# A change to a kernel

A Trainium2 kernel in raw Bass. Each change is traced through the code before it is run; then its result is given, and at the end why.

## The inputs

From the reference program:

~~~python
kernel_name = 'mk_decoder_postln_d2_seqx_r8_0da58d'
~~~

The reference program's inputs, by name, type and shape:

~~~text
x: float32 [8, 128, 256]
ctx_2048: float32 [8, 128, 256]
itok_BxS_0_1023: int32 [8, 128]
pos_BxS2: int32 [8, 128]
itok_BxS_4096_4607: int32 [8, 128]
L0_attn_freqs_cis: float32 [256, 32]
L0_attn_Wq: float32 [256, 3072]
L0_attn_Wkv_a: float32 [256, 128]
L0_attn_kv_gamma: float32 [64]
L0_attn_kv_beta: float32 [64]
L0_attn_Wkv_b: float32 [64, 4096]
L0_attn_Wout: float32 [2048, 256]
L0_xattn_W_kvc: float32 [256, 64]
L0_xattn_W_dq: float32 [256, 96]
L0_xattn_W_uq: float32 [96, 2048]
L0_xattn_W_qr: float32 [96, 1024]
L0_xattn_W_uk: float32 [64, 2048]
L0_xattn_W_kr: float32 [64, 64]
L0_xattn_W_uv: float32 [64, 2048]
L0_xattn_W_o: float32 [2048, 256]
L0_ffn_norm_w: float32 [256]
L0_ffn_gate_w: float32 [16, 256]
L0_ffn_gate_b: float32 [16]
L0_ffn_w1: float32 [16, 512, 256]
L0_ffn_b1: float32 [16, 512]
L0_ffn_w2: float32 [16, 256, 256]
L0_ffn_b2: float32 [16, 256]
L1_attn_W_in: float32 [256, 1024]
L1_attn_conv_w: float32 [512, 1, 3]
L1_attn_conv_b: float32 [512]
L1_attn_W_x: float32 [512, 160]
L1_attn_W_dt: float32 [128, 512]
L1_attn_b_dt: float32 [512]
L1_attn_A_log: float32 [512, 16]
L1_attn_D: float32 [512]
L1_attn_W_out: float32 [512, 256]
L1_xattn_Wq: float32 [2048, 256]
L1_xattn_Wk: float32 [512, 256]
L1_xattn_Wv: float32 [512, 256]
L1_xattn_Wo: float32 [256, 2048]
L1_xattn_q_norm_w: float32 [128]
L1_xattn_k_norm_w: float32 [128]
L1_ffn_SU_ug: float32 [256]
L1_ffn_SU_dp: float32 [1024]
L1_ffn_Wscale_ug: float32 [2048]
L1_ffn_Wscale_dp: float32 [256]
L1_ffn_W_up: float32 [1024, 256]
L1_ffn_W_gate: float32 [1024, 256]
L1_ffn_W_down: float32 [256, 1024]
~~~

## The kernel

This version passes the check below. Parts that the changes do not touch are left out, as marked.

~~~python
from contextlib import ExitStack
import concourse.bass as bass
from concourse import mybir
F32 = mybir.dt.float32
I32 = mybir.dt.int32
ALU = mybir.AluOpType
ACT = mybir.ActivationFunctionType
AX_X = mybir.AxisListType.X
P = 128
NB = 8
D = 256
KD = D // P
NT = NB * P
NH = 16
HG = 4
NG = NH // HG
RK = 64
RR = 64
DH = 128
QC = 96
# ... lines 21 to 23 left out
MD = DI // P
NS = 16
DTR = 128
KVH = 4
FF = 1024
NF = FF // P
LN_EPS = 1e-5
RMS_EPS = 1e-6
CHUNK = 512
# ... lines 33 to 41 left out
GROUPS = NB * NG
ATTEND = dict(xt=NB + 1, q=GROUPS + 1, tq=GROUPS, sc=GROUPS, tp=GROUPS, pv=GROUPS, to=GROUPS, y=NB, xs=NB + 1,
              qabs=GROUPS + 1, qt=GROUPS, exp=GROUPS, ot=GROUPS, rs=2 * NB, u=GROUPS + 1, rope=GROUPS + 1, max=GROUPS,
              pt=GROUPS, on=GROUPS, ln=NB, lna=NB, xb=NB + 1, band=GROUPS)
# ... lines 46 to 51 left out
def physical(name):
    st, _, n = name.partition("_")
# ... lines 54 to 58 left out
def at(name, n):
    st, _, short = name.partition("_")
    order = SHARED.get(st, st)
    return n + CREDIT + sum(EVENTS[x].get(short, 0) for x in order[:order.index(st)])
def build(nc, a, out):
    ctx = ExitStack()
    with ctx:
        sems = {}
        def sem(name):
            name = physical(name)
            if name not in sems:
                sems[name] = ctx.enter_context(nc.semaphore(name))
            return sems[name]
# ... lines 72 to 75 left out
        ident, hadamard, key_ids = consts[:, 0:P], consts[:, P:2 * P], consts[:, 2 * P:3 * P]
        small = sb("small", [P, 2256])
        angles = sb("angles", [P, 32 + 2 * NB * 64])
        cosines = sb("cosines", [P, 32 + 2 * NB * 64])
        sines = sb("sines", [P, 32 + 2 * NB * 64])
        area = sb("area", [P, 42760])
        area_f, area_0 = area[:, 0:10240], area[:, 10240:16640]
        area_g, area_1, area_2 = area[:, 16640:24320], area[:, 24320:28800], area[:, 28800:42760]
        PS = ctx.enter_context(nc.psum_tensor("PS", [P, 8, 512], F32))
        def place(area, start, *shape):
            n = 1
            for k in shape:
                n *= k
            v = area[:, start:start + n]
            if len(shape) == 2:
                v = v.rearrange("p (a b) -> p a b", a=shape[0])
            if len(shape) == 3:
                v = v.rearrange("p (a b c) -> p a b c", a=shape[0], b=shape[1])
            return v
        def bank(i, *shape):
            v = PS[:, i, :]
            n = 1
            for k in shape:
                n *= k
            v = PS[:, i, 0:n]
            if len(shape) == 2:
                v = v.rearrange("p (a b) -> p a b", a=shape[0])
            if len(shape) == 3:
                v = v.rearrange("p (a b c) -> p a b c", a=shape[0], b=shape[1])
            return v
# ... lines 106 to 138 left out
        ssm_cols = little(MD, 24)
# ... lines 140 to 153 left out
        wdq = place(area_1, 2048, KD, QC)
# ... lines 155 to 157 left out
        xs = place(area_2, 0, KD, P)
        q_tok = place(area_2, 256, 2, HG * DH)
# ... lines 160 to 163 left out
        o_norm = place(area_2, 4864, 2 * HG * RK // 2)
        oT = place(area_2, 5376, NH // 2, P)
        keyT = [place(area_2, 6400, NB, P), place(area_2, 7424, NB, P)]
        val = [place(area_2, 8448, NB, RK + 1), place(area_2, 8968, NB, RK + 1)]
        qcT = place(area_2, 9488, P)
# ... lines 169 to 171 left out
        x_now = place(area_2, 11920, D)
# ... lines 173 to 205 left out
        u_c = place(area_2, 2048, MD, CHUNK)
        dt = place(area_2, 4096, MD, CHUNK)
        dtu = place(area_2, 6144, MD, CHUNK)
        yg = place(area_2, 8192, MD, CHUNK)
# ... lines 210 to 221 stand in the diff
        wo1 = place(area_f, 6144, NH, D)
# ... lines 223 to 225 left out
        xs1 = place(area_e, 0, KD, P)
# ... lines 227 to 233 left out
        squares = probT1
# ... lines 235 to 240 stand in the diff
        z1 = place(angles, 768, D)
        fly = place(angles, 0, 2, NF, FF // P * 4)
        w_ug = place(area_0, 0, KD, 2 * FF)
        w_down = place(area_0, 2 * 2 * FF, NF, D)
# ... lines 245 to 253 left out
        OWNED = {
            "A": L0_OWNED,
            "B": L0_OWNED,
            "C": {"pe": "tt lg gt gb ha hb y", "act": "r tT gT gl e rs", "dve": "t up lin act acc lgs g x ln v2"},
# ... lines 258 to 265 stand in the diff
            for st in OWNED:
                for n in OWNED[st].get(who, "").split():
                    if physical(f"{st}_{n}") != f"{st}_{n}":
                        continue
                    eng.sem_inc(sem(f"{st}_{n}"), CREDIT)
# ... lines 271 to 273 left out
        def _(sp):
# ... lines 275 to 334 left out
        class Stage:
# ... lines 336 to 341 left out
            def s(self, n):
                return sem(f"{self.name}_{n}")
        stages = [Stage("A", 0, float((DH + RR) ** -0.5)), Stage("B", 1, float((DH + RR) ** -0.5))]
        @block.tensor
        def _(pe):
            start_counts(pe, "pe")
            mm = nc.tensor.matmul
            tr = nc.tensor.transpose
            def keys_values(st):
                if st.x:
                    pe.wait_ge(sem("d_ctx"), 64)
                    pe.wait_ge(sem("A_kvr"), at("A_kvr", 2))
                    for c in range(NC_):
# ... lines 355 to 361 stand in the diff
                               start=k == 0, stop=k == KD - 1)
                    pe.wait_ge(st.s("kvc"), at(st.name + "_kvc", 1))
                    for b in range(NB):
                        ins = mm(bank(b // 4, 4, DH)[:, b % 4, RK:DH], kv_cT[0:RK, b * P:(b + 1) * P], wkr[0:RK, :],
# ... lines 366 to 379 left out
            def fold(st, n0):
# ... lines 381 to 396 left out
                for jj in range(NH // 4):
                    if n >= 2:
                        pe.wait_ge(sem("fold_ev"), n - 1)
                    for j in range(2):
                        for h in range(2):
                            ins = mm(bank(4 + n % 2, 2, D)[RK * h:RK * h + RK, j, :], up_v[:, 4 * jj + 2 * j + h, :],
                                     w_o[:, 4 * jj + 2 * j + h, :], start=True, stop=True)
                    ins.then_inc(s, 1)
                    n += 1
# ... lines 406 to 425 stand in the diff
                    pe.wait_ge(s("qabs"), at(st.name + "_qabs", n))
                    if st.x:
                        ins = mm(bank(0, HG, DH), qcT[0:QC, :], wqx[0:QC, HG * g:HG * g + HG, :], start=True, stop=True)
                    else:
                        for k in range(KD):
# ... lines 431 to 441 stand in the diff
                    pe.wait_ge(s("max"), at(st.name + "_max", n - 1))
                    if not st.x:
                        pe.wait_ge(s("exp"), at(st.name + "_exp", n - 1))
# ... lines 445 to 447 left out
                    ins.then_inc(s("sc"), 1)
                def turn_p(n, g):
                    pe.wait_ge(s("exp"), at(st.name + "_exp", n + 1))
                    pe.wait_ge(s("pt"), at(st.name + "_pt", n))
                    for j in range(HG):
                        ins = tr(bank(4, HG, P)[:, j, :], prob[:, g % 2, j * P:(j + 1) * P], ident)
                    ins.then_inc(s("tp"), 1)
                def mix(n, b):
                    pe.wait_ge(s("pt"), at(st.name + "_pt", n + 1))
                    pe.wait_ge(s("on"), at(st.name + "_on", n))
                    for j in range(HG):
                        ins = mm(bank(5, HG, RK + 1)[:, j, :], probT[:, j * P:(j + 1) * P], st.val[:, b, :],
                                 start=True, stop=True)
# ... lines 461 to 507 stand in the diff
                    sequence(b)
# ... lines 509 to 595 left out
            with pe.Fori(0, NC_) as c:
# ... lines 597 to 619 left out
                def replicate(s):
                    pe.wait_ge(sem("D_b"), at("D_b", NS * c + s - 1))
                    pe.wait_ge(sem("D_hc"), at("D_hc", (NS * c + s - 1) * MD))
                    mm(PS[:, 4 + s % 2, :], ident[0:2 * NS, s:s + 1].broadcast_to([2 * NS, P]), bcT[0:2 * NS, :],
                       start=True, stop=True)
                    mm(PS[:, 6 + s % 2, :], ident[0:2 * NS, NS + s:NS + s + 1].broadcast_to([2 * NS, P]),
                       bcT[0:2 * NS, :], start=True, stop=True).then_inc(sem("D_rep"), 1)
# ... lines 627 to 637 stand in the diff
                    for k in range(MD):
                        ins = mm(bank(t // 2, 2, D)[:, t % 2, :], yg[:, k, t * P:(t + 1) * P], w_ssm[:, k, :],
# ... lines 640 to 672 left out
                turn_keys(b - 1)
# ... lines 674 to 687 stand in the diff
                ins.then_inc(sem("E_q"), 1)
# ... lines 689 to 716 left out
            def turn_p1(n, g):
                pe.wait_ge(sem("E_exp"), at("E_exp", n + 1))
                pe.wait_ge(sem("E_pt"), at("E_pt", n))
                for half in range(2):
                    for j in range(HG):
                        ins = tr(bank(4 + half, HG, P)[:, j, :],
                                 probs1[:, g % 2, j * 256 + half * P:j * 256 + (half + 1) * P], ident)
                ins.then_inc(sem("E_tp"), 1)
# ... lines 725 to 731 stand in the diff
            def sequence1(b, first=False, last=False):
                for g in range(NG):
# ... lines 734 to 749 stand in the diff
                            pe.wait_ge(sem("E_on"), at("E_on", n - 1))
                            for j in range(HG):
                                ins = tr(bank(1, HG, P)[:, j, :], o_norm1[:, j * DH:(j + 1) * DH], ident)
                            ins.then_inc(sem("E_to"), 1)
                        else:
# ... lines 755 to 760 stand in the diff
            pe.wait_ge(sem("K_vc"), at("K_vc", 2 * NB))
            turn_x1(0)
            queries1(0, 0, 0)
            sequence1(0, first=True)
            with pe.Fori(1, NB) as b:
# ... lines 766 to 772 stand in the diff
                for q in range(4):
                    ins = mm(PS[:, 4 * i + q, :], hadamard, src[:, q * 512:(q + 1) * 512], start=True, stop=True)
# ... lines 775 to 789 left out
            with pe.Fori(0, NC_) as c:
# ... lines 791 to 798 left out
                pe.wait_ge(sem("F_hid"), at("F_hid", NF * c + NF))
# ... lines 800 to 806 left out
        def _(act):
            start_counts(act, "act")
            nc.scalar.preload_act_table_set("natural_log_exp_and_others")
# ... lines 810 to 816 stand in the diff
                                   ACT.Copy).then_inc(s("kve"), 1)
                else:
# ... lines 819 to 821 left out
                    act.activation(rstd8, rstd8, ACT.Exp, scale=-0.5).then_inc(s("kvrs"), 1)
                    act.wait_ge(s("kvn"), at(st.name + "_kvn", 1))
                    act.activation(k_tok[:, :, 0:RK], st.val[:, :, 0:RK], ACT.Copy).then_inc(s("kve"), 1)
                act.wait_ge(s("kvt"), at(st.name + "_kvt", 1))
                act.activation(st.keyT.rearrange("p b k -> p (b k)"), PS[:, 2:4, :].rearrange("p c k -> p (c k)"),
                               ACT.Copy).then_inc(s("kvc"), 1)
            def fold(st, n0):
                n = n0
                rows = [(0, QC)] if st.x else [(0, P), (P, P)]
                for i, (r0, nr) in enumerate(rows):
                    for hh in range(2):
                        act.wait_ge(sem("fold_mm"), n + 1)
                        dst = wqx[0:QC, 8 * hh:8 * hh + 8, 0:RK] if st.x else wq0[:, i, 8 * hh:8 * hh + 8, 0:RK]
                        act.activation(dst, bank(4 + n % 2, 8, RK)[0:nr], ACT.Copy).then_inc(sem("fold_ev"), 1)
# ... lines 836 to 842 left out
            def attend(st):
# ... lines 844 to 856 stand in the diff
                    act.activation(q_tok[:, slot % 2, :], PS[:, 0, :], ACT.Copy).then_inc(s("qabs"), 1)
                def copy_q(n, g):
                    act.wait_ge(s("tq"), at(st.name + "_tq", n + 1))
                    act.wait_ge(s("sc"), at(st.name + "_sc", n - 1))
                    act.activation(qT[:, g % 2, :], PS[:, 1, :], ACT.Copy).then_inc(s("qt"), 1)
                def softmax(n, g):
                    act.wait_ge(s("max"), at(st.name + "_max", n + 1))
                    act.wait_ge(s("tp"), at(st.name + "_tp", n - 1))
                    src = masked[:, g % 2, :] if st.x else PS[:, 2 + g % 2, :]
                    for j in range(HG):
                        ins = act.activation(prob[:, g % 2, j * P:(j + 1) * P], src[:, j * P:(j + 1) * P], ACT.Exp,
                                             bias=negmax[:, g % 2, j:j + 1], scale=st.scale)
                    ins.then_inc(s("exp"), 1)
                def copy_o(n, g):
# ... lines 871 to 877 stand in the diff
                    act.wait_ge(s("ln"), at(st.name + "_ln", b))
                    act.activation(rstd, mv[:, 1:2], ACT.Ln, bias=eps_ln[:, 0:1]).then_inc(s("rs"), 1)
                    act.wait_ge(s("rs"), at(st.name + "_rs", 2 * b + 1))
                    act.activation(rstd, rstd, ACT.Exp, scale=-0.5).then_inc(s("rs"), 1)
# ... lines 882 to 884 left out
                def sequence(b, first=False, last=False):
                    for g in range(NG):
                        n = NG * b + g
                        if not last:
                            copy_q(n, g)
# ... lines 890 to 906 stand in the diff
                    sequence(b)
# ... lines 908 to 911 left out
            act.activation(cosines[:, :], cosines[:, :], ACT.Sin).then_inc(sem("trig"), 1)
# ... lines 913 to 918 left out
            act.activation(ssm_cols[:, :, 6:22], ssm_cols[:, :, 6:22], ACT.Exp).then_inc(sem("A_log"), 1)
# ... lines 920 to 960 left out
            with act.Fori(0, NC_) as c:
                nc.scalar.preload_act_table(ACT.Silu)
                for m in range(MD):
                    act.wait_ge(sem("D_xp"), at("D_xp", MD * c + m + 1))
                    act.activation(u_c[:, m, :], PS[:, m, :], ACT.Identity, bias=ssm_cols[:, m, 3:4],
                                   scale=ssm_cols[:, m, 1:2]).then_inc(sem("D_c1"), 1)
# ... lines 967 to 975 left out
                act.activation(dt_in, PS[:, 4, :], ACT.Copy).then_inc(sem("D_ev"), 1)
                act.activation(bcT[0:2 * NS, :], PS[0:2 * NS, 5, :], ACT.Copy).then_inc(sem("D_ev"), 1)
# ... lines 978 to 981 left out
                act.activation(sp_tmp, sp_tmp, ACT.Exp, scale=-1.0).then_inc(sem("D_sp"), 1)
                act.wait_ge(sem("D_sp"), at("D_sp", 3 * c + 2))
                act.activation(sp_tmp, sp_tmp, ACT.Ln, bias=one[:, 0:1]).then_inc(sem("D_sp"), 1)
                def copy_b(s):
                    act.wait_ge(sem("D_rep"), at("D_rep", NS * c + s + 1))
                    act.wait_ge(sem("D_dbu"), at("D_dbu", (NS * c + s - 1) * MD))
                    act.activation(b_rep[:, s % 2, :], PS[:, 4 + s % 2, :], ACT.Copy).then_inc(sem("D_b"), 1)
# ... lines 989 to 1000 stand in the diff
                act.wait_ge(sem("D_rs"), at("D_rs", 2 * c + 1))
                act.activation(rstd4, rstd4, ACT.Exp, scale=-0.5).then_inc(sem("D_rs"), 1)
            def keys_act(b):
                act.wait_ge(sem("K_kv" if False else "K_v"), at("K_kv" if False else "K_v", 2 * b))
                act.activation(cs1, ctxT[:, :, bass.ds(b * P, P)], ACT.Copy).then_inc(sem("K_cs"), 1)
# ... lines 1006 to 1008 left out
                for half in range(2):
# ... lines 1010 to 1014 left out
                    act.activation(val1[:, b, half, :], PS[:, 2 + half, :], ACT.Copy).then_inc(sem("K_vc"), 1)
                for half in range(2):
# ... lines 1017 to 1022 left out
                    act.activation(rms[:, half, :], rms[:, half, :], ACT.Exp, scale=-0.5).then_inc(sem("K_rs"), 1)
# ... lines 1024 to 1031 left out
            act.wait_ge(sem("D_ln"), at("D_ln", NB))
            keys_act(0)
            with act.Fori(1, NB) as b:
                keys_act(b)
                copy_keys(b - 1)
# ... lines 1037 to 1045 stand in the diff
                act.activation(q_tok1[:, slot, :], PS[:, 0, :], ACT.Copy).then_inc(sem("E_qabs"), 1)
            def inv_rms(n, slot):
# ... lines 1048 to 1052 left out
                act.activation(rms[:, slot, :], rms[:, slot, :], ACT.Exp, scale=-0.5).then_inc(sem("E_rq"), 1)
            def copy_q1(n, g):
                act.wait_ge(sem("E_tq"), at("E_tq", n + 1))
                act.wait_ge(sem("E_sc"), at("E_sc", n - 1))
                act.activation(qT1[:, g % 2, :], PS[:, 1, :], ACT.Copy).then_inc(sem("E_qt"), 1)
# ... lines 1058 to 1067 left out
            def copy_o1(n, g, done):
# ... lines 1069 to 1071 left out
                act.activation(oT1[:, HG * g:HG * g + HG, :], bank(1, HG, P), ACT.Copy).then_inc(sem("E_ot"), 1)
            def inv_std1(b):
# ... lines 1074 to 1077 left out
                act.activation(rstd, rstd, ACT.Exp, scale=-0.5).then_inc(sem("E_rs"), 1)
            def sequence1(b, first=False, last=False):
                for g in range(NG):
                    n = NG * b + g
                    if not last:
                        copy_q1(n, g)
# ... lines 1084 to 1090 stand in the diff
                        copy_o1(n - 2, (g - 2) % NG, b if g >= 2 else b - 1)
                    if not last:
# ... lines 1093 to 1102 left out
            for i in range(KD):
                act.wait_ge(sem("F_fold"), at("F_fold", i + 1 if i == 0 else 2))
                for q in range(4):
                    act.activation(w_ug[:, 1 - i, q * 512:(q + 1) * 512], PS[:, 4 * i + q, :], ACT.Copy,
                                   scale=signs16[:, i:i + 1]).then_inc(sem("F_fu"), 1)
# ... lines 1108 to 1125 left out
        def _(pool):
# ... lines 1127 to 1130 left out
            def fetch_x(st, b, ready):
# ... lines 1132 to 1135 left out
                pool.tensor_copy(x_now, X[:, b, :]).then_inc(sem(f"{st}_xb"), 1)
# ... lines 1137 to 1143 left out
            with pool.Fori(0, NC_) as c:
                pool.wait_ge(sem("D_dtu"), at("D_dtu", 2 * c + 1))
                for s in range(NS):
                    for m in range(MD):
# ... lines 1148 to 1155 stand in the diff
            def rotation(dst, i, b, row):
                for kind, (table, w) in enumerate(((cosines, qk_w), (sines, qk_signed))):
                    ins = pool.tensor_tensor(halves(dst[:, kind, :]),
                                             trig(table, i)[:, b, :].unsqueeze(1).broadcast_to([P, 2, 64]),
                                             halves(w[:, row, :]), ALU.mult)
# ... lines 1161 to 1167 stand in the diff
                pool.wait_ge(sem("K_u"), at("K_u", 2 * b))
                pool.wait_ge(sem("K_tab"), at("K_tab", b))
                pool.sem_inc(sem("pool_go"), 1)
                for i in range(2):
                    ins = rotation(rope_kt[:, i, :, :], i, b, 1)
                ins.then_inc(sem("K_tab"), 1)
            def fetch_x1(b, ready=True):
# ... lines 1175 to 1180 stand in the diff
                pool.wait_ge(sem("E_sq"), at("E_sq", n))
                pool.tensor_tensor(q_sq, q_tok1[:, slot, :], q_tok1[:, slot, :], ALU.mult).then_inc(sem("E_sq"), 1)
            def tables_q(b):
                pool.wait_ge(sem("E_u"), at("E_u", NG * b))
                pool.wait_ge(sem("E_tab"), at("E_tab", b))
                pool.sem_inc(sem("pool_go"), 1)
                rotation(rope_qt, 1, b % NB if isinstance(b, int) else b, 0).then_inc(sem("E_tab"), 1)
            def butterflies(b):
# ... lines 1189 to 1192 left out
                pool.sem_inc(sem("pool_go"), 1)
# ... lines 1194 to 1196 left out
                for step in range(3):
                    src, dst = buf[step], buf[step + 1]
                    if step > 0:
                        pool.wait_ge(sem("fly_step"), 4 * b + 1 + step)
                        pool.sem_inc(sem("pool_go"), 1)
# ... lines 1202 to 1209 left out
                pool.sem_inc(sem("E_fly"), 1)
            def sequence1(b):
# ... lines 1212 to 1217 stand in the diff
                butterflies(b)
# ... lines 1219 to 1223 left out
            pool.wait_ge(sem("K_kt"), at("K_kt", 2 * NB))
# ... lines 1225 to 1236 stand in the diff
            butterflies(NB - 1)
        @block.vector
        def _(dve):
# ... lines 1240 to 1245 left out
            tt, ts = dve.tensor_tensor, dve.tensor_scalar
# ... lines 1247 to 1320 left out
            def attend(st):
# ... lines 1322 to 1324 left out
                def rotate(n, slot):
                    q = place_q(slot)[:, :, RK:]
                    u = rope_u[:, slot % 2, :].rearrange("p (h d) -> p h d", h=HG)
                    w = rope_v[:, slot % 2, :].rearrange("p (h d) -> p h d", h=HG)
                    dve.wait_ge(s("qabs"), at(st.name + "_qabs", n + 1))
                    tt(u, q, cc, ALU.mult)
                    tt(w, q, sn, ALU.mult).then_inc(s("u"), 1)
                    dve.wait_ge(s("u"), at(st.name + "_u", n + 1))
                    v4 = lambda t: t.rearrange("p h (i f) -> p h i f", i=2)
                    tt(v4(place_q(slot)[:, :, RK:]), v4(u), v4(w)[:, :, ::-1, :], ALU.add).then_inc(s("rope"), 1)
# ... lines 1335 to 1349 left out
                    dve.tensor_copy(probT, PS[:, 4, :]).then_inc(s("pt"), 1)
                def normalise(n):
# ... lines 1352 to 1356 left out
                    tt(o_norm.rearrange("p (h d) -> p h d", h=HG), o[:, :, 0:RK],
                       rinv[:, 0, :].unsqueeze(2).broadcast_to([P, HG, RK]), ALU.mult).then_inc(s("on"), 1)
                def residual(b):
                    dve.wait_ge(s("y"), at(st.name + "_y", b + 1))
                    tt(z, X[:, b, :], PS[:, 7, 0:D], ALU.add).then_inc(s("lna"), 1)
                    dve.wait_ge(s("lna"), at(st.name + "_lna", b + 1))
# ... lines 1363 to 1366 left out
                def layernorm(b):
                    dve.wait_ge(s("v"), at(st.name + "_v", V_BASE[st.name] + 2 * b + 2))
                    dve.wait_ge(s("rs"), at(st.name + "_rs", 2 * b + 2))
                    ts(X[:, b, :], z, mv[:, 0:1], rstd[:, 0:1], ALU.subtract, ALU.mult).then_inc(s("ln"), 1)
# ... lines 1371 to 1384 stand in the diff
                            residual(b - 1)
                        if g == 3 and not first:
                            layernorm(b - 1)
                rotate(0, 0)
# ... lines 1389 to 1490 left out
            with dve.Fori(0, NC_) as c:
# ... lines 1492 to 1509 left out
                tt(dtu, dt, u_c, ALU.mult).then_inc(sem("D_dtu"), 1)
                dve.wait_ge(sem("D_dtu"), at("D_dtu", 2 * c + 1))
                dve.memset(dt.rearrange("p m (b t) -> p m b t", b=4)[:, :, :, 0], 1e37).then_inc(sem("D_dtu"), 1)
                for s in range(NS):
                    for m in range(MD):
# ... lines 1515 to 1528 stand in the diff
                    ins = dve.scalar_tensor_tensor(yg[:, m, :], u_c[:, m, :], ssm_cols[:, m, 5:6], PS[:, m, :],
# ... lines 1530 to 1532 left out
                tt(yg, yg, sz, ALU.mult).then_inc(sem("D_yg"), 1)
                residual4("D", c, 0)
            dve.wait_ge(sem("D_ln"), at("D_ln", NB))
            heads = lambda t: t.rearrange("p (h d) -> p h d", h=HG)
            swapped = lambda t: t.rearrange("p (h i f) -> p h i f", h=HG, i=2)
            def keys_dve(b):
                for half in range(2):
# ... lines 1540 to 1544 left out
                    tab = rope_kt[:, half, :, :]
# ... lines 1546 to 1564 left out
            def rotate1(n, slot):
                if slot == 0:
                    dve.wait_ge(sem("E_tab"), at("E_tab", n_seq[0] + 1))
                dve.wait_ge(sem("E_qabs"), at("E_qabs", n + 1))
                dve.wait_ge(sem("E_rope"), at("E_rope", n))
                tt(heads(rope_u1), heads(q_tok1[:, slot, :]), rope_qt[:, 0, :].unsqueeze(1).broadcast_to([P, HG, DH]), ALU.mult)
                tt(heads(rope_v1), heads(q_tok1[:, slot, :]), rope_qt[:, 1, :].unsqueeze(1).broadcast_to([P, HG, DH]), ALU.mult)\
                    .then_inc(sem("E_u"), 1)
                dve.wait_ge(sem("E_sq"), at("E_sq", n + 1))
                dve.wait_ge(sem("E_rq"), at("E_rq", 2 * n - 2))
                dve.tensor_reduce(sumsq[:, slot, :], heads(q_sq), AX_X, ALU.add).then_inc(sem("E_ss"), 1)
                dve.wait_ge(sem("E_u"), at("E_u", n + 1))
                tt(swapped(q_tok1[:, slot, :]), swapped(rope_u1), swapped(rope_v1)[:, :, ::-1, :], ALU.add)\
                    .then_inc(sem("E_rope"), 1)
# ... lines 1579 to 1597 left out
            def residual1(b):
                dve.wait_ge(sem("E_y"), at("E_y", b + 1))
                tt(z1, X[:, b, :], PS[:, 7, 0:D], ALU.add).then_inc(sem("E_lna"), 1)
                dve.wait_ge(sem("E_lna"), at("E_lna", b + 1))
# ... lines 1602 to 1609 left out
            n_seq = [0]
            def sequence1(b, first=False, last=False):
# ... lines 1612 to 1626 stand in the diff
                        residual1(b - 1)
# ... lines 1628 to 1724 left out
~~~

## The check

Each version is built for the chip and then run in the instruction-level simulator with its race detector on. The run must end, and the outputs must be finite and agree with the reference within bounds. A version can fail by a data race, a semaphore race, a deadlock, NaN or inf, wrong values, a read of memory that it has not written, or a refusal by the build. The simulator fills memory that was never written with NaN and refuses most reads of bytes that still belong to an earlier tile. The race detector takes semaphore waits and drains, with what follows from them, as order. Queue order serves between TensorE's matmuls and transposes, except in the row-tile case below; on another engine it does not order a compute instruction's write after an earlier compute instruction's read, whatever the distance. It also counts as data races, when nothing orders them, two engines on one PSUM bank and 32-partition quadrant, reads included; two matmuls from different row tiles of one tiling mode into one bank and quadrant; and two Pool instructions in which different Q7 cores both read or both write the same 16 partitions, the cores being counted from each operand's start partition. A wait on an engine's compute instruction covers its earlier compute instructions. Most reads of SBUF or PSUM bytes last written under another tensor's name are refused, padding included.

## Change 1, to the kernel above

~~~diff
--- before.py
+++ after.py
@@ -210,12 +210,12 @@
         sp_tmp = place(area_2, 8192, MD, CHUNK)
         bcT = place(area_2, 10240, CHUNK)
         dt_in = place(area_2, 10752, CHUNK)
-        decay = place(area_2, 11264, 2, CHUNK)
-        z4 = place(area_2, 12288, 4, D)
-        drive = place(area_1, 0, 2, CHUNK)
-        state = place(area_1, 1024, 2, CHUNK)
-        read_out = place(area_1, 2048, 2, CHUNK)
-        b_rep = place(area_1, 3072, 2, CHUNK)
+        decay = place(area_2, 11264, 4, CHUNK)
+        z4 = place(area_1, 0, 4, D)
+        drive = place(area_1, 0, 4, CHUNK)
+        state = place(area_1, 2048, 4, CHUNK)
+        read_out = place(area_2, 8192, 4, CHUNK)
+        b_rep = place(area_g, 6272, 2, CHUNK)
         wq1 = place(area_f, 0, KD, NH * DH)
         wk1 = place(area_f, 4096, KD, KVH * DH)
         wv1 = place(area_f, 5120, KD, KVH * DH)
@@ -235,6 +235,7 @@
         o_norm1 = place(area_e, 6656, HG * DH)
         oT1 = place(area_e, 7168, NH, P)
         cs1 = place(area_e, 7168, KD, P)
+        xs_next = cosines[:, 544:800]
         q_sq = place(area_e, 9216, HG * DH)
         rope_kt = place(angles, 0, 2, 2, DH)
         rope_qt = place(angles, 512, 2, DH)
@@ -258,8 +259,8 @@
             "D": {"pe": "xt xp zp bc dtp rep y o", "act": "xT c1 u sz ev sp b da rs",
                   "dve": "cv v dt dtu rd h hc yg ln m st", "pool": "dbu"},
             "K": {"pe": "xt k v kt", "act": "xs cs sq vc rs tc", "dve": "u ss kx kr", "pool": "xb tab"},
-            "E": {"pe": "xt q tq sc tp pv to y", "act": "xs qabs qt exp ot rs rq",
-                  "dve": "u rope ss nm max pt rc on lna v ln", "pool": "xb tab sq fly"},
+            "E": {"pe": "xt q tq sc tp pv to y", "act": "xa qabs qt exp ot rs rq",
+                  "dve": "u rope ss nm max pt rc on lna v ln", "pool": "xb tab sq fly xsp"},
             "F": {"pe": "fold fd xt g up o", "act": "fu xT sg rs", "dve": "fe hid m st ln"},
         }
         def start_counts(eng, who):
@@ -355,7 +356,7 @@
                         for k in range(KD):
                             ins = mm(PS[0:RK, 4 + c, :], wkvc[:, k, :], ctxT[:, k, c * CHUNK:(c + 1) * CHUNK],
                                      start=k == 0, stop=k == KD - 1)
-                    ins.then_inc(st.s("qc"), 1)
+                    ins.then_inc(sem("kvcT"), 1)
                     for b in range(NB):
                         for k in range(KD):
                             mm(bank(b // 4, 4, DH)[:, b % 4, 0:RK], ctxT[:, k, b * P:(b + 1) * P], wkvc[:, k, :],
@@ -406,20 +407,19 @@
                 return n
             def attend(st):
                 s = st.s
-                def turn_x(b, prologue=False):
+                def turn_x(b):
                     pe.wait_ge(s("xb"), at(st.name + "_xb", b + 1))
                     pe.wait_ge(s("xs"), at(st.name + "_xs", b))
-                    pe.wait_ge(s("lna"), at(st.name + "_lna", b - 1))
+                    if st.x:
+                        pe.wait_ge(s("qcs"), at(st.name + "_qcs", b))
                     for k in range(KD):
-                        ins = tr(PS[:, 7, 256 + k * P:256 + (k + 1) * P], x_now[:, k * P:(k + 1) * P], ident)
+                        ins = tr(PS[:, 6, k * P:(k + 1) * P], x_now[:, k * P:(k + 1) * P], ident)
                     ins.then_inc(s("xt"), 1)
-                    if st.x:
-                        pe.wait_ge(s("xs"), at(st.name + "_xs", b + 1))
-                        if not prologue:
-                            pe.wait_ge(s("ot"), at(st.name + "_ot", NG * b - 3))
-                        for k in range(KD):
-                            ins = mm(PS[0:QC, 6, 256:256 + P], wdq[:, k, :], xs[:, k, :], start=k == 0, stop=k == KD - 1)
-                        ins.then_inc(s("qc"), 1)
+                def compress(b):
+                    pe.wait_ge(s("xs"), at(st.name + "_xs", b + 1))
+                    for k in range(KD):
+                        ins = mm(PS[0:QC, 6, 256:256 + P], wdq[:, k, :], xs[:, k, :], start=k == 0, stop=k == KD - 1)
+                    ins.then_inc(s("qc"), 1)
                 def queries(n, b, g):
                     if g == 0:
                         pe.wait_ge(s("qcs" if st.x else "xs"), at(st.name + "_" + ("qcs" if st.x else "xs"), b + 1))
@@ -431,11 +431,11 @@
                             ins = mm(bank(0, HG, DH), xs[:, k, :], wq0[:, k, HG * g:HG * g + HG, :],
                                      start=k == 0, stop=k == KD - 1)
                     ins.then_inc(s("q"), 1)
-                def turn_q(n):
+                def turn_q(n, g):
                     pe.wait_ge(s("rope"), at(st.name + "_rope", n + 1))
-                    pe.wait_ge(s("qt"), at(st.name + "_qt", n))
+                    pe.wait_ge(s("ot"), at(st.name + "_ot", n - 2))
                     for j in range(HG):
-                        ins = tr(bank(1, HG, P)[:, j, :], q_tok[:, (g_of(n)) % 2, j * DH:(j + 1) * DH], ident)
+                        ins = tr(bank(1, HG, P)[:, j, :], q_tok[:, g % 2, j * DH:(j + 1) * DH], ident)
                     ins.then_inc(s("tq"), 1)
                 def scores(n, b, g):
                     pe.wait_ge(s("qt"), at(st.name + "_qt", n + 1))
@@ -461,47 +461,41 @@
                     ins.then_inc(s("pv"), 1)
                 def turn_o(n):
                     pe.wait_ge(s("on"), at(st.name + "_on", n + 1))
-                    pe.wait_ge(s("ot"), at(st.name + "_ot", n))
-                    if st.x and g_now[0] == 3 and last_now[0] is False:
-                        pe.wait_ge(s("qcs"), at(st.name + "_qcs", b_now[0] + 2))
                     for j in range(HG // 2):
-                        ins = tr(PS[:, 6, j * P:(j + 1) * P], o_norm[:, j * P:(j + 1) * P], ident)
+                        ins = tr(PS[:, 1, j * P:(j + 1) * P], o_norm[:, j * P:(j + 1) * P], ident)
                     ins.then_inc(s("to"), 1)
                 def project(b):
                     pe.wait_ge(s("ot"), at(st.name + "_ot", NG * b + NG))
                     pe.wait_ge(s("lna"), at(st.name + "_lna", b))
-                    pe.wait_ge(s("xs"), at(st.name + "_xs", b + 2))
                     for c in range(NH // 2):
                         ins = mm(PS[:, 7, 0:D], oT[:, c, :], st.wo[:, c, :], start=c == 0, stop=c == NH // 2 - 1)
                     ins.then_inc(s("y"), 1)
                 def sequence(b, first=False, last=False):
-                    b_now[0], last_now[0] = b, last
                     for g in range(NG):
                         n = NG * b + g
-                        g_now[0] = g
                         if not last:
-                            turn_q(n)
-                            if g < NG - 1:
-                                queries(n + 1, b, g + 1)
-                            else:
-                                turn_x(b + 1)
+                            turn_q(n, g)
+                            queries(n + 1, b + (g + 1) // NG, (g + 1) % NG)
                         if not (first and g < 2) and not (last and g > 1):
                             mix(n - 2, b if g >= 2 else b - 1)
                         if not last:
                             scores(n, b, g)
-                            if g == NG - 1:
-                                queries(n + 1, b + 1, 0)
+                            if g == 2 and st.x:
+                                compress(b + 1)
                         if not (first and g < 2) and not (last and g > 1):
+                            pe.wait_ge(s("qt"), at(st.name + "_qt", GROUPS if last else n + 1))
+                            pe.wait_ge(s("ot"), at(st.name + "_ot", n - 2))
                             turn_o(n - 2)
                         if not (first and g < 1) and not (last and g > 0):
                             turn_p(n - 1, g + 1)
+                        if g == 1 and not last:
+                            turn_x(b + 1)
                         if g == 2 and not first:
                             project(b - 1)
-                g_now, b_now, last_now = [0], [0], [False]
-                def g_of(n):
-                    return g_now[0]
                 pe.wait_ge(s("kvc"), at(st.name + "_kvc", 2))
-                turn_x(0, prologue=True)
+                turn_x(0)
+                if st.x:
+                    compress(0)
                 queries(0, 0, 0)
                 sequence(0, first=True)
                 with pe.Fori(1, NB) as b:
@@ -627,11 +621,11 @@
                 pe.wait_ge(sem("D_v"), at("D_v", c + 1))
                 replicate(0)
                 for s in range(NS):
-                    if s < NS - 1:
-                        replicate(s + 1)
                     for m in range(MD):
+                        if m == 1 and s < NS - 1:
+                            replicate(s + 1)
                         pe.wait_ge(sem("D_hc"), at("D_hc", (NS * c + s) * MD + m + 1))
-                        mm(PS[:, m, :], ident, read_out[:, m % 2, :], start=s == 0, stop=s == NS - 1)\
+                        mm(PS[:, m, :], ident, read_out[:, m, :], start=s == 0, stop=s == NS - 1)\
                             .then_inc(sem("D_y"), 1)
                 pe.wait_ge(sem("D_yg"), at("D_yg", c + 1))
                 for t in range(4):
@@ -674,14 +668,14 @@
             turn_keys(NB - 1)
             def turn_x1(b):
                 pe.wait_ge(sem("E_xb"), at("E_xb", b + 1))
-                pe.wait_ge(sem("E_xs"), at("E_xs", b))
+                pe.wait_ge(sem("E_xa"), at("E_xa", b))
                 pe.wait_ge(sem("E_lna"), at("E_lna", b - 1))
                 for k in range(KD):
                     ins = tr(PS[:, 7, 256 + k * P:256 + (k + 1) * P], x_now1[:, k * P:(k + 1) * P], ident)
                 ins.then_inc(sem("E_xt"), 1)
             def queries1(n, b, g):
                 if g == 0:
-                    pe.wait_ge(sem("E_xs"), at("E_xs", b + 1))
+                    pe.wait_ge(sem("E_xsp"), at("E_xsp", b + 1))
                 pe.wait_ge(sem("E_qabs"), at("E_qabs", n))
                 for k in range(KD):
                     ins = mm(PS[:, 0, :], xs1[:, k, :], wq1[:, k, g * 512:(g + 1) * 512], start=k == 0, stop=k == KD - 1)
@@ -725,7 +719,7 @@
             def project1(b):
                 pe.wait_ge(sem("E_ot"), at("E_ot", NG * b + NG))
                 pe.wait_ge(sem("E_lna"), at("E_lna", b))
-                pe.wait_ge(sem("E_xs"), at("E_xs", b + 2))
+                pe.wait_ge(sem("E_xa"), at("E_xa", b + 2))
                 for h in range(NH):
                     ins = mm(PS[:, 7, 0:D], oT1[:, h, :], wo1[:, h, :], start=h == 0, stop=h == NH - 1)
                 ins.then_inc(sem("E_y"), 1)
@@ -734,16 +728,11 @@
                     n = NG * b + g
                     if not last:
                         turn_q1(n, g)
-                        if g < NG - 1:
-                            queries1(n + 1, b, g + 1)
-                        else:
-                            turn_x1(b + 1)
+                        queries1(n + 1, b + (g + 1) // NG, (g + 1) % NG)
                     if not (first and g < 2) and not (last and g > 1):
                         mix1(n - 2, b if g >= 2 else b - 1, (g - 2) % NG)
                     if not last:
                         scores1(n, b, g)
-                        if g == NG - 1:
-                            queries1(n + 1, b + 1, 0)
                     if not (first and g < 2) and not (last and g > 1):
                         if last:
                             pe.wait_ge(sem("E_ot"), at("E_ot", n - 2))
@@ -755,6 +744,8 @@
                             turn_o1(n - 2)
                     if not (first and g < 1) and not (last and g > 0):
                         turn_p1(n - 1, (g - 1) % NG)
+                    if g == 1 and not last:
+                        turn_x1(b + 1)
                     if g == 2 and not first:
                         project1(b - 1)
             pe.wait_ge(sem("K_tc"), at("K_tc", 2 * NB))
@@ -766,7 +757,7 @@
                 sequence1(b)
             sequence1(NB, last=True)
             for n, count in (("lna", NB), ("ot", NB * NG), ("on", NB * NG), ("pt", NB * NG), ("exp", NB * NG),
-                             ("qabs", NB * NG + 1), ("xs", NB + 1), ("fly", NB)):
+                             ("qabs", NB * NG + 1), ("xa", NB + 1), ("fly", NB)):
                 pe.wait_ge(sem("E_" + n), at("E_" + n, count))
             for i in range(KD):
                 src = ctxT_flat if i == 0 else w_ug[:, 0, :]
@@ -810,7 +801,7 @@
             def keys_values(st):
                 s = st.s
                 if st.x:
-                    act.wait_ge(s("qc"), at(st.name + "_qc", 1))
+                    act.wait_ge(sem("kvcT"), 1)
                     act.activation(kv_cT[0:RK, :], PS[0:RK, 4:6, :], ACT.Copy).then_inc(s("kvc"), 1)
                     act.wait_ge(s("kvr"), at(st.name + "_kvr", 2))
                     act.activation(k_tok[:, :, 0:RK], PS[:, 0:2, :].rearrange("p c (a d) -> p (c a) d", a=4)[:, :, 0:RK],
@@ -844,13 +835,13 @@
                 s = st.s
                 def copy_x(b):
                     act.wait_ge(s("xt"), at(st.name + "_xt", b + 1))
-                    act.wait_ge(s("qc" if st.x else "q"), at(st.name + "_" + ("qc" if st.x else "q"), b + 1 if st.x else NG * b))
-                    act.activation(xs, PS[:, 7, 256:512].rearrange("p (k t) -> p k t", k=KD), ACT.Copy)\
+                    act.wait_ge(s("qc" if st.x else "q"), at(st.name + "_" + ("qc" if st.x else "q"), b if st.x else NG * b))
+                    act.activation(xs, PS[:, 6, 0:256].rearrange("p (k t) -> p k t", k=KD), ACT.Copy)\
                        .then_inc(s("xs"), 1)
-                    if st.x:
-                        act.wait_ge(s("qc"), at(st.name + "_qc", b + 2))
-                        act.wait_ge(s("q"), at(st.name + "_q", NG * b))
-                        act.activation(qcT[0:QC, :], PS[0:QC, 6, 256:256 + P], ACT.Copy).then_inc(s("qcs"), 1)
+                def copy_compressed(b):
+                    act.wait_ge(s("qc"), at(st.name + "_qc", b + 1))
+                    act.wait_ge(s("q"), at(st.name + "_q", NG * b))
+                    act.activation(qcT[0:QC, :], PS[0:QC, 6, 256:256 + P], ACT.Copy).then_inc(s("qcs"), 1)
                 def copy_queries(n, slot):
                     act.wait_ge(s("q"), at(st.name + "_q", n + 1))
                     act.wait_ge(s("tq"), at(st.name + "_tq", n - 1))
@@ -871,7 +862,7 @@
                     act.wait_ge(s("to"), at(st.name + "_to", n + 1))
                     if g == 0:
                         act.wait_ge(s("y"), at(st.name + "_y", n_b(n)))
-                    act.activation(oT[:, 2 * g:2 * g + 2, :], PS[:, 6, 0:256].rearrange("p (a t) -> p a t", a=2),
+                    act.activation(oT[:, 2 * g:2 * g + 2, :], PS[:, 1, 0:256].rearrange("p (a t) -> p a t", a=2),
                                    ACT.Copy).then_inc(s("ot"), 1)
                 def inv_std(b):
                     act.wait_ge(s("v"), at(st.name + "_v", V_BASE[st.name] + 2 * b + 2))
@@ -890,17 +881,19 @@
                         if not (first and g < 1) and not (last and g > 0):
                             softmax(n - 1, (g - 1) % NG)
                         if not last:
-                            if g < NG - 1:
-                                copy_queries(n + 1, g + 1)
-                            else:
+                            if g == 2 and st.x:
                                 copy_x(b + 1)
-                                copy_queries(n + 1, 0)
+                            copy_queries(n + 1, g + 1)
+                            if g == 2:
+                                (copy_compressed if st.x else copy_x)(b + 1)
                         if not (first and g < 2) and not (last and g > 1):
                             cur[0] = b if g >= 2 else b - 1
                             copy_o(n - 2, (g - 2) % NG)
                         if g == 3 and not first:
                             inv_std(b - 1)
                 copy_x(0)
+                if st.x:
+                    copy_compressed(0)
                 copy_queries(0, 0)
                 sequence(0, first=True)
                 with act.Fori(1, NB) as b:
@@ -989,12 +982,12 @@
                 copy_b(0)
                 act.wait_ge(sem("D_dtu"), at("D_dtu", 2 * c + 2))
                 for s in range(NS):
-                    if s < NS - 1:
-                        copy_b(s + 1)
                     for m in range(MD):
                         n = (NS * c + s) * MD + m
-                        act.wait_ge(sem("D_h"), at("D_h", n - 1))
-                        act.activation(decay[:, m % 2, :], dt[:, m, :], ACT.Exp, scale=ssm_cols[:, m, 6 + s:7 + s])\
+                        if m == 2 and s < NS - 1:
+                            copy_b(s + 1)
+                        act.wait_ge(sem("D_h"), at("D_h", n - 3))
+                        act.activation(decay[:, m, :], dt[:, m, :], ACT.Exp, scale=ssm_cols[:, m, 6 + s:7 + s])\
                            .then_inc(sem("D_da"), 1)
                 act.wait_ge(sem("D_st"), at("D_st", 9 * c + 9))
                 act.activation(rstd4, mv4[:, :, 1], ACT.Ln, bias=eps_ln[:, 0:1]).then_inc(sem("D_rs"), 1)
@@ -1037,9 +1030,8 @@
             copy_keys(NB - 1)
             def copy_x1(b):
                 act.wait_ge(sem("E_xt"), at("E_xt", b + 1))
-                act.wait_ge(sem("E_q"), at("E_q", NG * b))
-                act.activation(xs1, PS[:, 7, 256:512].rearrange("p (k t) -> p k t", k=KD), ACT.Copy)\
-                   .then_inc(sem("E_xs"), 1)
+                act.wait_ge(sem("E_xsp"), at("E_xsp", b))
+                act.activation(xs_next, PS[:, 7, 256:512], ACT.Copy).then_inc(sem("E_xa"), 1)
             def copy_queries1(n, slot):
                 act.wait_ge(sem("E_q"), at("E_q", n + 1))
                 act.wait_ge(sem("E_tq"), at("E_tq", n - 1))
@@ -1084,7 +1076,7 @@
                     if not (first and g < 1) and not (last and g > 0):
                         softmax1(n - 1, (g - 1) % 2)
                     if not last:
-                        if g == NG - 1:
+                        if g == 2:
                             copy_x1(b + 1)
                         copy_queries1(n + 1, (g + 1) % 2)
                     if not (first and g < 2) and not (last and g > 1):
@@ -1148,8 +1140,8 @@
                         n = (NS * c + s) * MD + m
                         if m == 0:
                             pool.wait_ge(sem("D_b"), at("D_b", NS * c + s + 1))
-                        pool.wait_ge(sem("D_h"), at("D_h", n - 1))
-                        pool.tensor_tensor(drive[:, m % 2, :], dtu[:, m, :], b_rep[:, s % 2, :], ALU.mult)\
+                        pool.wait_ge(sem("D_h"), at("D_h", n - 3))
+                        pool.tensor_tensor(drive[:, m, :], dtu[:, m, :], b_rep[:, s % 2, :], ALU.mult)\
                             .then_inc(sem("D_dbu"), 1)
             trig = lambda t, i: t[:, 32 + i * 512:32 + (i + 1) * 512].rearrange("p (b f) -> p b f", b=NB)
             halves = lambda t: t.rearrange("p (i f) -> p i f", i=2)
@@ -1161,7 +1153,7 @@
                 return ins
             pool.wait_ge(sem("signed"), 1)
             with pool.Fori(0, NB) as b:
-                pool.wait_ge(sem("D_ln"), at("D_ln", b + 1))
+                pool.wait_ge(sem("D_ln"), at("D_ln", NB))
                 pool.wait_ge(sem("K_xt"), at("K_xt", b))
                 pool.wait_ge(sem("K_xb"), at("K_xb", b))
                 pool.tensor_copy(x_now1, X[:, b, :]).then_inc(sem("K_xb"), 1)
@@ -1175,6 +1167,10 @@
                 pool.wait_ge(sem("E_xt"), at("E_xt", b))
                 pool.wait_ge(sem("E_xb"), at("E_xb", b))
                 pool.tensor_copy(x_now1, X[:, b, :]).then_inc(sem("E_xb"), 1)
+            def move_x(b):
+                pool.wait_ge(sem("E_xa"), at("E_xa", b + 1))
+                pool.wait_ge(sem("E_q"), at("E_q", NG * b))
+                pool.tensor_copy(xs1.rearrange("p k t -> p (k t)"), xs_next).then_inc(sem("E_xsp"), 1)
             def square_q(n, slot):
                 pool.wait_ge(sem("E_qabs"), at("E_qabs", n + 1))
                 pool.wait_ge(sem("E_ss"), at("E_ss", n))
@@ -1212,6 +1208,7 @@
                 square_q(NG * b + 1, 1)
                 fetch_x1(b + 1)
                 square_q(NG * b + 2, 0)
+                move_x(b + 1)
                 square_q(NG * b + 3, 1)
                 tables_q(b + 1)
                 square_q(NG * b + 4, 0)
@@ -1225,12 +1222,14 @@
             pool.wait_ge(sem("d_ffn"), 32)
             fetch_x1(0)
             tables_q(0)
+            move_x(0)
             square_q(0, 0)
             with pool.Fori(0, NB - 1) as b:
                 sequence1(b)
             square_q(NG * (NB - 1) + 1, 1)
             fetch_x1(NB)
             square_q(NG * (NB - 1) + 2, 0)
+            move_x(NB)
             square_q(NG * (NB - 1) + 3, 1)
             tables_q(NB)
             square_q(NG * NB, 0)
@@ -1371,14 +1370,12 @@
                 def sequence(b, first=False, last=False):
                     for g in range(NG):
                         n = NG * b + g
-                        if not last and g < NG - 1:
+                        if not last:
                             rotate(n + 1, g + 1)
                         if not (first and g < 2) and not (last and g > 1):
                             normalise(n - 2)
                         if not last:
                             maximum(n, b, g)
-                            if g == NG - 1:
-                                rotate(n + 1, 0)
                         if not (first and g < 1) and not (last and g > 0):
                             copy_p(n - 1)
                         if g == 2 and not first:
@@ -1515,14 +1512,14 @@
                         n = (NS * c + s) * MD + m
                         dve.wait_ge(sem("D_da"), at("D_da", n + 1))
                         dve.wait_ge(sem("D_dbu"), at("D_dbu", n + 1))
-                        dve.wait_ge(sem("D_h"), at("D_h", n))
-                        dve.tensor_tensor_scan(state[:, m % 2, :], decay[:, m % 2, :], drive[:, m % 2, :], 0.0,
+                        dve.wait_ge(sem("D_hc"), at("D_hc", n - 3))
+                        dve.tensor_tensor_scan(state[:, m, :], decay[:, m, :], drive[:, m, :], 0.0,
                                                ALU.mult, ALU.add).then_inc(sem("D_h"), 1)
                         dve.wait_ge(sem("D_h"), at("D_h", n + 1))
-                        dve.wait_ge(sem("D_y"), at("D_y", n - 1))
+                        dve.wait_ge(sem("D_y"), at("D_y", n - 3))
                         if m == 0:
                             dve.wait_ge(sem("D_rep"), at("D_rep", NS * c + s + 1))
-                        tt(read_out[:, m % 2, :], state[:, m % 2, :], PS[:, 6 + s % 2, :], ALU.mult)\
+                        tt(read_out[:, m, :], state[:, m, :], PS[:, 6 + s % 2, :], ALU.mult)\
                             .then_inc(sem("D_hc"), 1)
                 dve.wait_ge(sem("D_y"), at("D_y", (c + 1) * NS * MD))
                 for m in range(MD):
@@ -1612,15 +1609,13 @@
                 for g in range(NG):
                     n = NG * b + g
                     n_seq[0] = b
-                    if not last and g < NG - 1:
+                    if not last:
+                        n_seq[0] = b + (g + 1) // NG
                         rotate1(n + 1, (g + 1) % 2)
                     if not (first and g < 2) and not (last and g > 1):
                         normalise1(n - 2, g % 2)
                     if not last:
                         maximum1(n, g % 2)
-                        if g == NG - 1:
-                            n_seq[0] = b + 1
-                            rotate1(n + 1, 0)
                     if not (first and g < 1) and not (last and g > 0):
                         copy_p1(n - 1)
                     if g == 2 and not first:
~~~

### Trace

1. The diff, in order.
- Layouts: `decay`, `drive`, `state`, `read_out` go from 2 to 4 slots; `z4` moves to area_1 0..1024, `b_rep` to area_g 6272..7296, `read_out` to area_2 8192..10240 (over `yg`, `sp_tmp`).
- `xs_next = cosines[:, 544:800]`.
- Stage E signals: `xs` becomes `xa`, pool gains `xsp`.
- `keys_values`: increments `kvcT` in place of `qc`.
- Attend (A, B): the x transpose moves to bank 6, `compress` is split out, `turn_o` goes to bank 1, `queries` is issued earlier.
- D: `replicate` and `copy_b` move inside the m loop; scan and readout waits become n-3.
- E: the x transpose is earlier, with `xs_next` and Pool `move_x`.
- The Pool K loop waits `D_ln` at NB. DVE rotates early at g=3.

2. Layout sizes. MD=4 follows from `u_c` 2048..4096 with CHUNK 512. `decay` is 11264..13312, inside 13960. `drive` 0..2048 and `state` 2048..4096 fit area_1's 4480. `b_rep` ends at 7296 of area_g's 7680. `z4` aliases `drive`: `residual4` runs after `D_y` reaches (c+1)*64, so the scans that read `drive` are complete. The next chunk's Pool write to `drive` waits `D_dtu` at 2c+1, a DVE increment that comes after `residual4` in DVE order. A wait on an engine's compute instruction covers its earlier compute instructions. Any ScalarE or TensorE readers of `z4` would lie in lines left out.

3. `read_out` over `yg` and `sp_tmp`. `yg` is written after the wait `D_y >= (c+1)*64`, so every read of `read_out` is done. In the next chunk `read_out` is first written after `D_hc`/`D_h` waits. Its earlier user `sp_tmp` is last written by the Ln activation, then read to form `dt`; `dtu` reads `dt`, and the readout waits `D_da`, whose ScalarE instructions follow. The PE read of `yg` in the output projection is covered by the `D_o` increment, which `residual4` must wait for. `bcT` starts at 10240, exactly the end of `read_out`. This closes.

4. D loop, slots by m. The scan n writes `state[m]`, last read by readout n-4; wait `D_hc >= n-3` means readouts 0..n-4 are done. Decay n overwrites slot m, read by scan n-4; `D_h >= n-3` covers it. Drive does the same. Readout n overwrites `read_out[m]`, read by matmul n-4; `D_y >= n-3` covers it. The last three trips of one chunk carry into the next by the same count, 64 per chunk.

5. `replicate(s+1)` at m=1: it waits `D_b >= 16c+s+1` on the value at argument NS*c+(s+1)-1, so `copy_b(s-1)`, the previous use of bank 4+(s+1)%2, is covered. It also waits `D_hc >= (16c+s)*4`, all readouts of s-1, which used bank 6+(s+1)%2. Is there a cycle? `copy_b(s+1)` at m=2 waits `D_rep >= s+2`, issued by PE after the matmul for (s,0), which needs `D_hc` for (s,0), needing decay (s,0), already issued at m=0. `copy_b` also waits `D_dbu >= (16c+s)*4`, drives of step s-1, done without step s+1. Nothing circles. b_rep slot (s+1)%2 is last read by drives of s-1: covered.

6. `decay` ACT write over other users: 12288..13312 held `z4` before and is now free of it. `b_rep` in area_g 6272..7296: the owners of area_g lie in lines left out, so whether an unseen tile shares that range cannot be settled here.

7. `kvcT`: `sem(name)` passes through `physical`, which partitions on "_"; "kvcT" has no underscore. Other plain names such as `signed` and `trig` use no CREDIT, and the wait is `sem("kvcT"), 1`. Only B (st.x) increments it. `qc` now counts from 0: `compress(b)` makes it b+1, and `copy_compressed` waits b+1. Does `EVENTS` or another table hold the old B count of `qc`? `ATTEND` lists no `qc`; B is the stage with x, and its table is left out. If `qc` is not shared, no later base depends on it.

8. Attend A, PE sequence, g=3: `queries(n+1, b+1, 0)` waits `xs >= b+2`. ScalarE gives `copy_x(b+1)` at g=2 after `copy_queries(n+1, 3)`. It waits `q >= 4b+4` on argument NG*(b+1): n+1=4b+3 is the last group, issued by PE at g=2. `xt` b+2 comes from `turn_x` at PE g=1. `turn_x` needs `xb` b+2 from Pool's fetch; its `ready` argument is in lines left out. In ScalarE's `copy_queries(n+1, g+1)` at g=3, slot is 4, 4%2=0: correct.

9. Bank 6 hazards. `turn_x(b+1)` writes 6[0:256]; previous reader `copy_x(b)`, closed by `xs >= b+1`. In B the compress output at 6[256:384] was read by `copy_compressed(b)`, closed by `qcs >= b+1`. `compress(b+1)` writes bank 6 after `xs` b+2, so ScalarE has finished reading. `turn_o` no longer uses bank 6.

10. Bank 1. `turn_q(n)` writes all of bank 1; readers are `copy_q(n-1)` and `copy_o(n-3)`. It waits `ot >= n-2`, so `copy_o(n-3)` is done. Is `copy_q(n-1)` done? The PE waited `qt >= n` in `scores(n-1)`, earlier on its queue, on every trip. `turn_o(n-2)` waits `qt >= n+1` and `ot >= n-2`. For last, n=32,33: `qt >= 32`, and `ot >= 30, 31`, all produced. Next, `scores(n)` preceded with `qt`, so no cycle there. ScalarE order at n: copy_q(n), softmax(n-1), copy_queries, copy_o(n-2). PE `turn_q(n+1)` needs `ot >= n-1`, that is `copy_o(n-2)`, which needs `to` n-1 from `turn_o(n-2)` earlier in PE. Fine.

11. Deadlock check in B at g=2. ScalarE: copy_q(n), softmax(n-1), `copy_x(b+1)` needing `xt` b+2 (PE g=1) and `qc >= b+1`; then copy_queries, then `copy_compressed` needing `qc >= b+2` and `q >= 4b+4`. PE at g=2: turn_q, queries(n+1), mix(n-2), scores(n), compress waiting `xs`. Softmax(n-1) needs max(n-1), from scores(n-1). `qcT` is read by queries up to 4b+3, done. At PE g=3 `queries` waits `qcs` b+2. No circle.

12. DVE at g=3: `rotate(n+1, 4)`: `place_q(slot)` is left out; if it indexes without %2 slot 4 would be outside the 2-slot `q_tok`. The old g loop already called `rotate(n+1, g+1)` with slots 1..3, and `q_tok` has two slots, so slots 2 and 3 would have failed too; `rope_u` uses slot%2. Its `qabs` n+2 comes from ScalarE `copy_queries` at g=3, which follows softmax(n-1), whose max DVE issued one trip earlier. PE's `queries(n+1)` precedes scores(n). No circle. `cc, sn` tables for the position are per partition of the drawn code, in lines left out.

13. Bank 7: `project(b-1)` at g=2 now shares bank 7 only with `residual`, closed by `lna >= b` on argument b-1. It formerly also waited `xs`, whose reader has left the bank.

14. E. `turn_x1(b+1)` at PE g=1 writes bank 7 halves; it waits `xa >= b+1` and `lna` at argument b, meaning residuals 0..b-1. `project1(b-1)` comes at g=2, later, and `residual1(b-1)` then follows. With argument b+1, `lna` is at `b+1-1 = b`, so `residual1(b-1)` must be done. That residual waits `E_y >= b`, given only by `project1(b-1)`, which PE issues at g=2 of trip b, after `turn_x1(b+1)` at g=1. For b=0 the wait is 0 and passes. For b=1, PE at g=1 waits for `E_lna` one residual; `residual1(0)` needs `project1(0)`, at g=2 of b=1.

15. That needs a check on whether the credit makes it harmless: `at` adds CREDIT, and `start_counts` increments each owned semaphore by CREDIT, so they cancel. `E_lna` is owned by DVE, and `residual1` is printed with one `E_lna` increment per visible body; the lines of `residual1` after its wait on b+1 are left out, but that very wait `at("E_lna", b + 1)` fixes one count per b. So `turn_x1(2)` waits for `residual1(0)`, behind `project1(0)`, behind itself on the in-order PE queue.

16. The old code had `turn_x1(b+1)` at g=3, after `project1(b-1)` at g=2, and so satisfied the wait. Stage A/B dropped the same `lna` wait; E kept it. `project1` also waits `xa >= b+1` (argument b-1+2), which `copy_x1(b)` supplied, so only the `lna` wait blocks.

17. Remaining places: `move_x` on Pool waits `E_q` at NG*b and `xa`; `xs_next` in `cosines` 544:800 overlaps the table at i=1, 544..1056, which `trig(table, 1)` reads in `tables_q`. `rotation(rope_qt, 1, b, 0)` reads `trig(cosines, 1)[:, b, :]` at columns 544+64b. `copy_x1` would overwrite blocks 0..3 of it: a possible wrong-value fault, or a write unordered with Pool reads, for `tables_q(1)` to `(3)`. Those start from `copy_x1(0)`, before trip 0 ends, yet end only in outputs of a run that completes.

18. Forecast. The `lna` wait is met on every schedule at b=1, g=1. The `cosines` overlap may bring an earlier race: `tables_q(0)` on Pool is followed by `move_x(0)`, while `copy_x1(0)` waits on `E_xt`, from `turn_x1(0)`, which follows `fetch_x1(0)`, issued before `tables_q(0)`. Its ScalarE write at 544:800 against the Pool read at 544:608 has no printed order. However, i=1 may be the context or the query table; the printed call uses 1 for queries, so the overlap stands. That race comes in E's prologue, ahead of the hang at b=1, and the detector reports it when it reaches it. Is a wait on `E_tab` in between? `copy_x1(0)` waits `E_xt` 1 and `E_xsp` 0 only, neither of which covers `tables_q(0)`. A build that finds the cycle statically would report the hang first, but in raw Bass the cycle appears in the run, after the race. The race is ranked first, the hang second.

Verdict before the run: it fails with a data race (chance of passing: 3 in 100).

### Result

The version failed with a data race.

~~~text
RaceCondition: Single-core race (core 0)
WRITE(cosines_sb) without proper synchronization with prior op READ(cosines_sb) which is Pool instruction #195, but this WRITE is only synchronized with Pool instructions through #194.
Prior Instruction I-4750 :  PL TensorTensor out=[dt.float32@angles_sb_set+512:[[1056, 128], [1, 128]]] in=[dt.float32@cosines_sb_set+544:[[1056, 128], [0, 2], [1, 64]], dt.float32@small_sb_set+400:[[2256, 128], [1, 128]]] op=AluOpType.mult 
[cut]
~~~

## Trying a fix

Steps 17 and 18 found it: `copy_x1(0)` writes `cosines` 544:800 unordered with Pool #195, `tables_q(0)`; its wait reaches only #194, likely `fetch_x1(0)`. Moving `xs_next` to 32:288, the i=0 table, preserves the query table. The hang of steps 14 to 16 is mended too.

~~~diff
--- before.py
+++ after.py
@@ -236,5 +236,5 @@
         oT1 = place(area_e, 7168, NH, P)
         cs1 = place(area_e, 7168, KD, P)
-        xs_next = cosines[:, 544:800]
+        xs_next = cosines[:, 32:288]
         q_sq = place(area_e, 9216, HG * DH)
         rope_kt = place(angles, 0, 2, 2, DH)
@@ -670,5 +670,5 @@
                 pe.wait_ge(sem("E_xb"), at("E_xb", b + 1))
                 pe.wait_ge(sem("E_xa"), at("E_xa", b))
-                pe.wait_ge(sem("E_lna"), at("E_lna", b - 1))
+                pe.wait_ge(sem("E_lna"), at("E_lna", b - 2))
                 for k in range(KD):
                     ins = tr(PS[:, 7, 256 + k * P:256 + (k + 1) * P], x_now1[:, k * P:(k + 1) * P], ident)
@@ -748,4 +748,6 @@
                         turn_x1(b + 1)
                     if g == 2 and not first:
+                        if not last:
+                            pe.wait_ge(sem("E_xa"), at("E_xa", b + 2))
                         project1(b - 1)
             pe.wait_ge(sem("K_tc"), at("K_tc", 2 * NB))
~~~

The i=0 table is last read by Pool in K, before `fetch_x1(0)`, so the `E_xb` and `E_xt` chain covers it. `turn_x1(b + 1)` now waits for `residual1(b - 2)`, the last bank 7 reader then possible. `project1(b - 1)` must in turn wait for `copy_x1(b + 1)`, hence the added `E_xa` count, skipped in the last sequence. Left-out users of `cosines` and of the E waits are the main risk. Chance of passing: 80 in 100.

The patched version passed the check.

The run confirms the first and second hunks together (not run on a chip); no run tested one alone. The added `E_xa` wait is not proven and likely redundant. The forecast says `project1(b - 1)` "must in turn wait"; but `copy_queries1` follows `copy_x1(b + 1)`, `rotate1` waits for it, `normalise1` follows, and `turn_o1`, left out, likely waits `E_on`. The staging buffer and early transpose stay.

## Why change 1 failed

The rule, that unordered accesses to the same bytes are a race when at least one is a write, comes from the check. The kernel before the change copied x straight into `xs1`, so the table was untouched. A wait alone would leave later `tables_q` calls reading x as cosines.

A chip is harmed: table values still needed are destroyed, and the Trainium skill's architecture page says engines run independently except through semaphores.

For the hang: an in-order queue cannot wait for what its own later instruction starts.

The trace in hindsight. The forecast was right, by the right cause. Steps 17 and 18 decided it.

Step 5 is false: `replicate(s+1)` "waits `D_b >= 16c+s+1`"; the value is 16c+s, which still covers `copy_b(s-1)`. Step 13 is false: "closed by `lna >= b`"; `project(b-1)` waits b-1, residuals through b-2, which are the ones that read bank 7 before it.

Steps 3, 6 and 12 rested partly on left-out lines (the `dt` formation, area_g's tenants, `place_q`). The patched version keeps those layouts and passes, which settles them for the check. The message settles step 18's doubt whether i=1 is the query table: its output is `rope_qt`. The hang of steps 14 to 16 follows from the code, but no run reached it: the race came first, and the patched version no longer has that wait.

To carry over. When a change parks a new buffer inside an existing table, compute the table's column range, find its last read, and check that the first write is ordered after that read. When an issue moves earlier, re-derive each wait it carries against what the same queue now issues later.
